# A change to a kernel

A Trainium2 kernel in raw Bass. Each change is traced through the code before it is run; then its result is given, and at the end why.

## The inputs

From the reference program:

~~~python
kernel_name = 'mk_vit_tower_postln_d2_tok_img512_r4_1fc5e0'
~~~

The reference program's inputs, by name, type and shape:

~~~text
x: float32 [32, 3, 96, 96]
L0_tok_W_main: float32 [64, 768]
L0_tok_b_main: float32 [64]
L0_tok_W_sx: float32 [16, 768]
L0_tok_b_sx: float32 [16]
L0_tok_W_sy: float32 [16, 768]
L0_tok_b_sy: float32 [16]
L0_tok_ln_g: float32 [128]
L0_tok_ln_b: float32 [128]
L0_attn_ke_w1: float32 [128, 128]
L0_attn_ke_b1: float32 [128]
L0_attn_ke_w2: float32 [128, 64]
L0_attn_ke_b2: float32 [64]
L0_attn_qe_w1: float32 [128, 128]
L0_attn_qe_b1: float32 [128]
L0_attn_qe_w2: float32 [128, 64]
L0_attn_qe_b2: float32 [64]
L0_attn_amp_w: float32 [128, 64]
L0_attn_amp_b: float32 [64]
L0_attn_v_w: float32 [128, 128]
L0_attn_v_b: float32 [128]
L0_attn_ln_g: float32 [128]
L0_attn_ln_b: float32 [128]
L0_attn_out_w: float32 [128, 128]
L0_attn_out_b: float32 [128]
L0_ffn_gamma: float32 [128]
L0_ffn_beta: float32 [128]
L0_ffn_Wd: float32 [64, 128, 128]
L0_ffn_spline_bases: float32 [64, 128, 16]
L0_ffn_spline_slopes: float32 [64, 128, 16]
L0_ffn_Wu: float32 [64, 128, 128]
L0_ffn_scale: float32 [64]
L1_attn_W_qkvb: float32 [1544, 128]
L1_attn_W_o: float32 [128, 512]
L1_attn_ln_g: float32 [128]
L1_attn_ln_b: float32 [128]
L1_ffn_gate_w: float32 [8, 128]
L1_ffn_w1: float32 [8, 512, 128]
L1_ffn_w2: float32 [8, 128, 512]
L1_ffn_w3: float32 [8, 512, 128]
L1_ffn_sw1: float32 [512, 128]
L1_ffn_sw2: float32 [128, 512]
~~~

## The kernel

This version passes the check below. Parts that the changes do not touch are left out, as marked.

~~~python
from contextlib import ExitStack
import concourse.bass as bass
from concourse import mybir
from concourse.alu_op_type import AluOpType as ALU
F32 = mybir.dt.float32
BF16 = mybir.dt.bfloat16
I32 = mybir.dt.int32
U8 = mybir.dt.uint8
ACT = mybir.ActivationFunctionType
X = mybir.AxisListType.X
D = 128
NIMG, NPATCH = 32, 36
TI = 11
PI = 3 * NPATCH
NI = TI * PI
NT = 9
N = NT * 128
IMG = 12 * 12
KF = 96
NBLK = (NIMG + 1) * IMG
CH = 396
EPS = 1e-5
# ... lines 23 to 25 left out
GRID = 16
NH, HD = 8, 64
INNER = 512
NOV = NT - 1
GRP = 4
TILES4 = [(0, 4), (4, 8), (8, 11)]
TILES9 = [(0, 4), (4, 8), (8, 9)]
CONST = [("ident", 128), ("maskimg", PI), ("maskN", 128), ("maskC", 128), ("maskS", 128), ("triS", 128), ("triI", 128),
         ("slot", N), ("tile_end", 8), ("expert1", E0), ("invnorm", 1), ("sin_scale", 1), ("sin_bias", 1), ("kcol", 1), ("k128", 1),
         ("slotcol", NT), ("keybias", E0), ("prefer", E1), ("one", 1)]
ROWS = ["tok_g", "tok_b", "v_b", "out_b", "l1_g", "l1_b"]
COLS = ["tok_bias", "ke_b1", "qe_b1", "ke_b2", "qe_b2", "amp_b", "ln_g", "ln_b", "gamma", "beta"]
def places():
    at, o = {}, 0
    for n, w in CONST:
        at[n] = (o, o + w)
        o += w
    return at, o
CAT, NCONST = places()
def vit_kernel(nc, A, out, stop=99, dbg=None):
    with ExitStack() as ctx:
        def sb(name, shape, dt=F32):
            return ctx.enter_context(nc.sbuf_tensor(name, shape, dt))
        cst = sb("cst", [128, NCONST])
        C = {n: cst[:, a:b] for n, (a, b) in CAT.items()}
        rows = sb("rows", [128, len(ROWS) * 128])
        R = {n: rows[:, i * 128:(i + 1) * 128] for i, n in enumerate(ROWS)}
# ... lines 53 to 60 left out
        regW = sb("regW", [128, 2 * E0 * 128])
# ... lines 62 to 68 left out
        qkvw = sb("qkvw", [128, 3 * 512 + 8])
        wo = sb("wo", [128, 4 * 128])
        B = [sb(f"B{i}", [128, NI if i < 4 else N + 128]) for i in range(6)]
        HA = sb("HA", [128, TI, 128])
        HB = sb("HB", [128, TI, 128])
# ... lines 74 to 100 left out
        def heads(t):
            return t[:, 0:NH * 128].rearrange("p (h f) -> p h f", h=NH)
# ... lines 103 to 107 left out
        xT = regW[:, 4096:4096 + N]
        rhs_v = [regW[:, a:a + 512].rearrange("p (h e) -> p h e", h=NH) for a in (15392, 5248)]
        delta = B[0][:, 0:NH * 65].rearrange("p (h e) -> p h e", h=NH)
        resid = B[0][:, 520:520 + 512].rearrange("p (h e) -> p h e", h=NH)
        nt, ct, smm, nn, n2 = (heads(B[i]) for i in range(1, 6))
        ww, n2t = heads(sb("ww", [128, NH * 128])), heads(sb("n2t", [128, NH * 128]))
        nt, ct, smm, ww = ([t, heads(regW[:, a:a + 1024])] for t, a in ((nt, 8192), (ct, 9216), (smm, 10240), (ww, 11264)))
        outT = n2t.rearrange("p h f -> p (h f)")[:, 0:512]
        ov_wd, ov_wu = (t.rearrange("p h f -> p (h f)") for t in (ww[0], n2t))
        sums = sb("sums", [128, 16])
        hscs = sb("hscs", [128, 2, 6, NH])
# ... lines 119 to 123 left out
        ps = ctx.enter_context(nc.psum_tensor("ps", [128, 4096], F32))
        def bank(b, n=512, p=128):
            return ps[0:p, b * 512:b * 512 + n]
        S = {}
        def sems(*names):
            for n in names:
                S[n] = ctx.enter_context(nc.semaphore(n))
# ... lines 131 to 136 left out
             "accs_copied", "hn_ready", "posrow_ready")
        sems("tab_split", "tab_ps", "tab_used", "mask_ready", "mask_used", "hs_ready", "h2_ready", "h2T_ready", "rows_used")
        sems("qk_ps", "v_ps", "relu_done", "vb_done", "prod_done", "ft_ps", "ft_done", "gram_ps", "nt_done", "gram_used", "beta_ps", "beta_done", "xT_ps", "xT_done",
             "n_ps", "n_done", "w_done", "n2_ps", "n2_done", "a_ps", "a_done", "n4_done", "x_ps", "x8_done", "e_ps",
             "d_done", "t_ps", "q_done", "o_ps", "o_done", "ot_ps", "ot_done", "y_ps", "y_done", "l1_step", "rv_done")
        sems("h3_ready", "h3T_ready", "gate_ps", "s1_ps", "s1_used", "sh_ps", "up_ps", "silu_done", "up_used", "g_done",
             "y1_ps", "y1_copied", "ov1_ready", "ffn_wd_used", "h3T_ps", "top_ready", "wtop_exp", "es_copied")
        block = ctx.enter_context(nc.Block())
        count = {}
        WG = (E0 + NOV) // GRP
        def window_starts(eng, a, n):
            return nc.values_load_multi_w_load_instructions(
                offs[0:1, a:a + n], engines=[eng.engine], min_val=0, max_val=N,
                skip_runtime_bounds_check_because="slots, from counts of the N tokens, or N for the padding")[1]
        def late_weights(eng, a, n, top):
            return nc.values_load_multi_w_load_instructions(
                ovx[0:1, a:a + n], engines=[eng.engine], min_val=0, max_val=top,
                skip_runtime_bounds_check_because="an expert's number times its width, zero for unused windows")[1]
        def post(ins, name):
            ins.then_inc(S[name], 1)
            count[name] = count.get(name, 0) + 1
        def done(eng, ins, name):
            post(ins, name)
            eng.wait_ge(S[name], count[name])
        J = {}
# ... lines 162 to 165 left out
        def job_bank(n):
            return ((n + 6) % 8) * 512
        PER = dict(qk_ps=1, v_ps=1, relu_done=1, vb_done=1, prod_done=1, ft_ps=8, ft_done=8, gram_ps=4,
                   nt_done=4, gram_used=4, n_ps=2, n_done=2, w_done=2, n2_ps=2, n2_done=2, a_ps=2, a_done=2, n4_done=2, x_ps=2,
                   x8_done=2, e_ps=8, d_done=8, t_ps=6, q_done=6, o_ps=2, o_done=2, ot_ps=1, ot_done=1, y_ps=1, y_done=1, rv_done=1)
        QK_BANK, V_BANK = 5, 7
        FT_BANK = [5, 6, 7, 6, 7, 6, 7, 6]
        GRAM_BANK = [5, 5, 5, 7]
        N_BANK, N2_BANK, A_BANK, X_BANK = [0, 1], [(2, 3), (4, 0)], [(1, 2), (3, 4)], [0, 1]
        E_BANK, T_BANK, O_BANK, OT_BANK, Y_BANK = [2, 3], [4, 0], [1, 4], 2, 3
        def wait_tile(eng, j):
            return lambda name, c: eng.wait_ge(S[name], j * PER[name] + c)
        @block.sync
        def _(sp):
            def load(dst, src, name):
                sp.dma_start(dst, src).then_inc(S[name], 16)
# ... lines 182 to 198 left out
            if stop > 3:
                sp.wait_ge(S["win_ps"], 2 * WG)
                for dst, n in ((w1, "w1"), (sw1, "sw1"), (sw2, "sw2")):
                    load(dst, A[n], "in_ffn")
                sp.wait_ge(S["y_done"], NT - 1)
                sp.wait_ge(S["v_ps"], NT)
                load(w3, A["w3"], "in_ffn2")
                load(w2, A["w2"], "in_ffn2")
            if stop < 5:
                for n, v in (("in_wd", 16), ("in_wu", 16), ("in_att", 16), ("in_tab", 32), ("in_qkv", 48)):
                    sp.wait_ge(S[n], v)
            if stop == 1:
                sp.wait_ge(S["h0_ready"], 1)
# ... lines 212 to 226 left out
        def _(pe):
            I = C["ident"]
# ... lines 229 to 243 left out
            def job(n):
                if n >= 8:
                    pe.wait_ge(S["job_used"], n - 7)
                return job_bank(n)
            def tiles_T(what, src, p, groups, w):
                for g, (a, b) in enumerate(groups):
                    o = job(J[what] + g)
                    for t in range(a, b):
                        last = nc.tensor.transpose(ps[:, o + (t - a) * w:o + (t - a) * w + w], src[0:p, t, :], I[0:p, 0:p])
                    post(last, "job_ps")
            def columns(what, w, src, ready):
                for g in range(3):
                    o = job(J[what] + g)
                    pe.wait_ge(S["job_used"], ready + g + 1)
                    post(nc.tensor.matmul(ps[:, o:o + CH], w, src[:, g * CH:(g + 1) * CH], start=True, stop=True), "job_ps")
            def att_w(i):
                return attw[:, i * 128:(i + 1) * 128]
# ... lines 261 to 332 left out
            def route(E, r, dup):
# ... lines 334 to 338 left out
                M = dup * E
# ... lines 340 to 376 left out
            def zero_acc():
                for b, (s, e) in enumerate(TILES9):
                    nc.tensor.matmul(bank(5 + b, (e - s) * 128), zb[:, 0:128], zb[:, 0:(e - s) * 128], start=True, stop=False,
                                     skip_group_check=True)
# ... lines 381 to 403 left out
            def columns_to_rows(r):
                for t in range(NT):
                    last = nc.tensor.transpose(ps[:, 1536 + t * 128:1536 + (t + 1) * 128], B[5][:, t * 128:(t + 1) * 128], I)
                post(last, "yT_ps")
# ... lines 408 to 438 left out
            def mm(o, lhsT, rhs, n=128):
                return nc.tensor.matmul(ps[:, o:o + n], lhsT, rhs, start=True, stop=True)
            def per_half(h, head):
                for i in range(4):
                    last = head(4 * h + i, i)
                return last
            def queries_keys_values(j):
                if j:
                    wait_tile(pe, j - 1)("gram_used", 3)
                x = xT[:, j * 128:(j + 1) * 128]
                mm(QK_BANK * 512, x, qkvw[:, 0:512], 512)
                mm(QK_BANK * 512 + 512, x, qkvw[:, 512:1024], 512).then_inc(S["qk_ps"], 1)
                if j:
                    wait_tile(pe, j - 1)("gram_used", 4)
                mm(V_BANK * 512, x, qkvw[:, 1024:1536], 512).then_inc(S["v_ps"], 1)
            def features_T(j, h):
                w = wait_tile(pe, j)
                if h == 0:
                    w("prod_done", 1)
                if h == 2:
                    w("vb_done", 1)
                if h >= 3:
                    w("ft_done", h - 1)
                for v in range(2):
                    for i, src in enumerate((8 + h, h)):
                        o = FT_BANK[h] * 512 + (v * 2 + i) * 128
                        last = nc.tensor.transpose(ps[:, o:o + 128], feat[:, v, src, :], I)
                last.then_inc(S["ft_ps"], 1)
            def gram(j, q):
                w = wait_tile(pe, j)
                w("ft_done", 2 * q + 2)
                if q in (1, 2):
                    w("gram_used", q)
                for i in range(2):
                    o = GRAM_BANK[q] * 512 + i * 256
                    for v in range(2):
                        last = nc.tensor.matmul(ps[:, o:o + 256], featT[:, 2 * q + i, v, 0:128], featT[:, 2 * q + i, v, :],
                                                start=(v == 0), stop=(v == 1))
                last.then_inc(S["gram_ps"], 1)
            def turn_n(j, h):
                wait_tile(pe, j)("gram_used", 2 * h + 2)
                per_half(h, lambda hd, i: nc.tensor.transpose(ps[:, N_BANK[h] * 512 + i * 128:N_BANK[h] * 512 + (i + 1) * 128],
                                                              nt[j % 2][:, hd, :], I)).then_inc(S["n_ps"], 1)
            def square(j, h):
                w = wait_tile(pe, j)
                w("n_done", h + 1)
                if h == 0 and j:
                    w("y_done", 0)
                a, b = N2_BANK[h]
                per_half(h, lambda hd, i: mm(a * 512 + i * 128, nn[:, hd, :], nt[j % 2][:, hd, :]))
                per_half(h, lambda hd, i: mm(b * 512 + i * 128, nt[j % 2][:, hd, :], nn[:, hd, :])).then_inc(S["n2_ps"], 1)
            def second_factor(j, h):
                w = wait_tile(pe, j)
                w("n2_done", h + 1)
                w("w_done", h + 1)
                a, b = A_BANK[h]
                per_half(h, lambda hd, i: mm(a * 512 + i * 128, n2[:, hd, :], ww[j % 2][:, hd, :]))
                per_half(h, lambda hd, i: mm(b * 512 + i * 128, n2t[:, hd, :], n2[:, hd, :])).then_inc(S["a_ps"], 1)
            def third_factor(j, h):
                w = wait_tile(pe, j)
                w("a_done", h + 1)
                w("n4_done", h + 1)
                per_half(h, lambda hd, i: mm(X_BANK[h] * 512 + i * 128, n2t[:, hd, :], ww[j % 2][:, hd, :])).then_inc(S["x_ps"], 1)
            def solve_first(j, h):
                w = wait_tile(pe, j)
                w("x8_done", h + 1)
                w("rv_done", 1)
                per_half(h, lambda hd, i: mm(E_BANK[h] * 512 + i * 64, nn[:, hd, :], rhs_v[j % 2][:, hd, :], 64)).then_inc(S["e_ps"], 1)
            def blocks_below(j, h, r):
                wait_tile(pe, j)("d_done", 2 * r + h + 1)
                per_half(h, lambda hd, i: mm(T_BANK[h] * 512 + i * 64, ct[j % 2][:, hd, :], delta[:, hd, 0:64], 64)).then_inc(S["t_ps"], 1)
            def solve_again(j, h, r):
                wait_tile(pe, j)("q_done", 2 * r + h + 1)
                per_half(h, lambda hd, i: mm(E_BANK[h] * 512 + i * 64, nn[:, hd, :], resid[:, hd, :], 64)).then_inc(S["e_ps"], 1)
            def outputs(j, h):
                wait_tile(pe, j)("d_done", 6 + h + 1)
                per_half(h, lambda hd, i: mm(O_BANK[h] * 512 + i * 65, smm[j % 2][:, hd, :], delta[:, hd, :], 65)).then_inc(S["o_ps"], 1)
            def outputs_T(j):
                wait_tile(pe, j)("o_done", 2)
                for i in range(4):
                    last = nc.tensor.transpose(ps[:, OT_BANK * 512 + i * 128:OT_BANK * 512 + i * 128 + 128],
                                               regA[:, 8704 + i * 128:8704 + i * 128 + 128], I)
                last.then_inc(S["ot_ps"], 1)
            def project(j):
                wait_tile(pe, j)("ot_done", 1)
                for i in range(4):
                    last = nc.tensor.matmul(ps[:, Y_BANK * 512:Y_BANK * 512 + 128], outT[:, i * 128:(i + 1) * 128],
                                            wo[:, i * 128:(i + 1) * 128], start=(i == 0), stop=(i == 3))
                last.then_inc(S["y_ps"], 1)
            def both(piece, *args):
                for h in range(2):
                    piece(args[0], h, *args[1:])
# ... lines 531 to 537 left out
                last = mm(1536 + t * NH, xT[:, t * 128:(t + 1) * 128], qkvw[:, 1536:1536 + NH], NH)
            last.then_inc(S["beta_ps"], 1)
            pe.wait_ge(S["beta_done"], 1)
            queries_keys_values(0)
            for h in range(NH):
                features_T(0, h)
                if h in (2, 4, 6):
                    gram(0, h // 2 - 1)
            gram(0, 3)
            for j in range(NT):
                f = j + 1 if j + 1 < NT else None
                both(turn_n, j)
                if f:
                    queries_keys_values(f)
                both(square, j)
                both(second_factor, j)
                both(third_factor, j)
                fill = iter([[(features_T, 0), (features_T, 1)], [(features_T, 2), (gram, 0)], [(features_T, 3)],
                             [(features_T, 4), (gram, 1)], [(features_T, 5)], [(features_T, 6), (gram, 2)], [(features_T, 7)],
                             [(gram, 3)]])
                def next_fill():
                    for piece, i in next(fill) if f else ():
                        piece(f, i)
                next_fill()
                both(solve_first, j)
                for r in range(3):
                    next_fill()
                    both(blocks_below, j, r)
                    next_fill()
                    both(solve_again, j, r)
                next_fill()
                both(outputs, j)
                outputs_T(j)
                project(j)
            if stop == 4:
                return
# ... lines 574 to 610 left out
            def down(k):
                pe.wait_ge(S["g_done"], k + 1)
                if k >= 2:
                    pe.wait_ge(S["y1_copied"], k - 1)
                for c in range(4):
                    wt = w2[:, k * INNER + c * 128:k * INNER + (c + 1) * 128] if k < E1 else ov1[:, k % 2, 2, c * 128:(c + 1) * 128]
                    last = nc.tensor.matmul(ps[:, 2048 + (k % 2) * 512:2176 + (k % 2) * 512], wt, gg[:, k % 2, c * 128:(c + 1) * 128],
                                            start=(c == 0), stop=(c == 3))
                post(last, "y1_ps")
# ... lines 620 to 635 left out
        def _(act):
# ... lines 637 to 641 left out
            def consume(n):
                act.wait_ge(S["job_ps"], n + 1)
                return job_bank(n)
            def columns(what, dst, func, **kw):
                for g in range(3):
                    o = consume(J[what] + g)
                    post(nc.scalar.activation(dst[:, g * CH:(g + 1) * CH], ps[:, o:o + CH], func, **kw), "job_used")
# ... lines 649 to 703 left out
            def posrow(r):
                act.wait_ge(S["rows_ps"], 2 * r + 2)
                post(nc.scalar.activation(B[3][:, 0:N], ps[:, 1536:1536 + N], ACT.Copy), "posrow_ready")
            def copy_windows(p):
                for g in range(WG):
                    at = window_starts(act, g * GRP, GRP)
                    act.wait_ge(S["win_ps"], p * WG + g + 1)
                    for i in range(GRP):
                        o = (g % 4) * 512 + i * 128
                        ins = nc.scalar.activation(B[5][:, bass.ds(at[i], 128)], ps[:, o:o + 128], ACT.Copy)
                        done(act, ins, "win_copied")
            def rows_out(r):
                act.wait_ge(S["yT_ps"], r + 1)
                post(nc.scalar.activation(HA[:, 0:NT, :], ps[:, 1536:1536 + N].rearrange("p (t d) -> p t d", d=128), ACT.Copy),
                     "accs_copied")
# ... lines 719 to 731 left out
            def relu_parts(j):
                w = wait_tile(act, j)
                w("qk_ps", 1)
                if j:
                    w("prod_done", 0)
                qk = ps[:, QK_BANK * 512:QK_BANK * 512 + 1024].rearrange("p (h e) -> p h e", h=16)
                nc.scalar.activation(relus[:, :, 2:66], qk, ACT.Relu)
                nc.scalar.activation(relus[:, :, 0:2], qk[:, :, 62:64], ACT.Relu, scale=-1.0)
                nc.scalar.activation(relus[:, :, 66:130], qk, ACT.Relu, scale=-1.0).then_inc(S["relu_done"], 1)
            def values(j):
                w = wait_tile(act, j)
                w("v_ps", 1)
                if j:
                    w("rv_done", 0)
                nc.scalar.activation(vals, ps[:, V_BANK * 512:(V_BANK + 1) * 512].rearrange("p (h e) -> p h e", h=NH),
                                     ACT.Copy).then_inc(S["vb_done"], 1)
            def features_T(j, h):
                wait_tile(act, j)("ft_ps", h + 1)
                o = FT_BANK[h] * 512
                nc.scalar.activation(featT[:, h, :, :], ps[:, o:o + 512].rearrange("p (v f) -> p v f", v=2), ACT.Copy).then_inc(S["ft_done"], 1)
            def evac(dst, bank_, h):
                return nc.scalar.activation(dst[:, 4 * h:4 * h + 4, :], bank(bank_).rearrange("p (h f) -> p h f", h=4), ACT.Copy)
            act.wait_ge(S["xT_ps"], 1)
            nc.scalar.activation(xT, ps[:, 0:N], ACT.Copy).then_inc(S["xT_done"], 1)
            act.wait_ge(S["beta_ps"], 1)
            nc.scalar.activation(beta[:], bank(3, NT * NH).rearrange("p (t h) -> p t h", h=NH), ACT.Sigmoid).then_inc(S["beta_done"], 1)
            relu_parts(0)
            values(0)
            for h in range(NH):
                features_T(0, h)
            for j in range(NT):
                f = j + 1 if j + 1 < NT else None
                w = wait_tile(act, j)
                for h in range(2):
                    w("n_ps", h + 1)
                    evac(nn, N_BANK[h], h).then_inc(S["n_done"], 1)
                if f:
                    relu_parts(f)
                    values(f)
                for h in range(2):
                    w("n2_ps", h + 1)
                    evac(n2t, N2_BANK[h][0], h)
                    evac(n2, N2_BANK[h][1], h).then_inc(S["n2_done"], 1)
                for h in range(2):
                    w("a_ps", h + 1)
                    evac(n2t, A_BANK[h][1], h).then_inc(S["n4_done"], 1)
                if f:
                    for h in range(NH):
                        features_T(f, h)
                w("ot_ps", 1)
                nc.scalar.activation(outT, bank(OT_BANK), ACT.Copy).then_inc(S["ot_done"], 1)
            if stop == 4:
                return
            act.wait_ge(S["h3T_ps"], 1)
            post(nc.scalar.activation(B[0][:, 0:N], ps[:, 0:N], ACT.Copy), "h3T_ready")
# ... lines 787 to 800 left out
            def silu(k):
                act.wait_ge(S["up_ps"], k + 1)
                if k >= 2:
                    act.wait_ge(S["g_done"], k - 1)
                post(nc.scalar.activation(sg[:, k % 2, :], ps[:, (k % 2) * 1024:(k % 2) * 1024 + 512], ACT.Silu), "silu_done")
            def result(k):
                if k % 4 == 0:
                    starts[:] = window_starts(act, k, 4)
                act.wait_ge(S["y1_ps"], k + 1)
                if k:
                    act.wait_ge(S["y1_copied"], k)
                post(nc.scalar.activation(B[5][:, bass.ds(starts[k % 4], 128)], ps[:, 2048 + (k % 2) * 512:2176 + (k % 2) * 512],
                                          ACT.Copy), "y1_copied")
# ... lines 814 to 820 left out
        def _(pool):
# ... lines 822 to 824 left out
            def inv_sqrt(n, p, t):
                pool.wait_ge(S["var_ready"], n)
                post(nc.gpsimd.tensor_tensor(rstd[0:p, 0:t], rstd[0:p, 0:t], mhalf[0:p, 0:t], ALU.pow), "rstd_ready")
# ... lines 828 to 850 left out
            inv_sqrt(5, 128, NT)
            if stop == 3:
                return
            for j in range(NT):
                for h in range(2):
                    wait_tile(pool, j)("nt_done", 2 * h + 2)
                    nc.gpsimd.tensor_tensor(ww[j % 2][:, 4 * h:4 * h + 4, :], C["ident"].unsqueeze(1).to_broadcast([128, 4, 128]),
                                            nt[j % 2][:, 4 * h:4 * h + 4, :], ALU.subtract).then_inc(S["w_done"], 1)
            inv_sqrt(6, 128, NT)
            inv_sqrt(7, 128, NT)
            if stop > 4:
# ... lines 862 to 873 left out
        def _(dve):
            def step(ins):
                done(dve, ins, "dve_step")
# ... lines 877 to 890 left out
            def over_tiles(row, p, t):
                return row[0:p, :].unsqueeze(1).to_broadcast([p, t, 128])
            def affine(buf, p, t, g, b, name):
                step(nc.vector.tensor_tensor(buf[0:p, 0:t, :], buf[0:p, 0:t, :], over_tiles(g, p, t), ALU.mult))
                done(dve, nc.vector.tensor_tensor(buf[0:p, 0:t, :], buf[0:p, 0:t, :], over_tiles(b, p, t), ALU.add), name)
# ... lines 896 to 919 left out
            def phase(i):
                dve.wait_ge(S["job_used"], J["w2k"] + 3 * i + 3)
                b = B[3 + i]
                done(dve, nc.vector.tensor_scalar(b[64:128, 0:NI], b[64:128, 0:NI], BELOW1, -BELOW1, ALU.min, ALU.max), "phase_held")
# ... lines 924 to 968 left out
            def sign(dst, src, tmp, times):
                step(nc.vector.tensor_scalar(tmp, src, 0.0, times, ALU.is_gt, ALU.mult))
                step(nc.vector.tensor_scalar(src, src, 0.0, times, ALU.is_lt, ALU.mult))
                step(nc.vector.tensor_tensor(dst, tmp, src, ALU.subtract))
# ... lines 973 to 984 left out
            def route(E, r, dup, weight):
                M = dup * E
# ... lines 987 to 1021 left out
            def perm_to(r):
                for j in range(NT):
                    n = r * 18 + j
                    if n >= 2:
                        dve.wait_ge(S["perm_used"], n - 1)
                    post(nc.vector.tensor_scalar(B[1 + j % 2][:, 0:N], C["slot"], pos[:, j:j + 1], None, ALU.is_equal), "perm_made")
            def perm_from(r):
                for s_ in range(NT):
                    n = r * 18 + 9 + s_
                    dve.wait_ge(S["perm_used"], n - 1)
                    post(nc.vector.tensor_scalar(B[1 + n % 2][:, 0:N], B[3][:, 0:N], C["slotcol"][:, s_:s_ + 1], None,
                                                 ALU.is_equal), "perm_made")
# ... lines 1034 to 1072 left out
            def own(ins):
                own_steps[0] += 1
                ins.then_inc(S["l1_step"], 1)
                dve.wait_ge(S["l1_step"], own_steps[0])
            def per_head(v, h, n):
                return v[:, 4 * h:4 * h + 4].unsqueeze(2).to_broadcast([128, 4, n])
            def products(j):
                wait_tile(dve, j)("relu_done", 1)
                qk = ps[:, QK_BANK * 512:QK_BANK * 512 + 1024].rearrange("p (h e) -> p h e", h=16)
                for v in range(2):
                    nc.vector.scalar_tensor_tensor(feat[:, v, :, 0:64], qk, 0.0, relus[:, :, 1 - v:65 - v], ALU.max, ALU.mult)
                    last = nc.vector.scalar_tensor_tensor(feat[:, v, :, 64:128], qk, 0.0, relus[:, :, 65 - v:129 - v], ALU.min, ALU.mult)
                last.then_inc(S["prod_done"], 1)
            def feature_sums(j, v):
                if v == 0:
                    wait_tile(dve, j)("prod_done", 1)
                return nc.vector.tensor_reduce(sums[:] if v == 0 else srow[:, 0:16], feat[:, v], X, ALU.add, apply_absolute_value=True)
            def head_scales(j):
                hsc = hscs[:, j % 2]
                own(nc.vector.tensor_tensor(sums[:], sums[:], srow[:, 0:16], ALU.add))
                sq, sk = sums[:, 0:8], sums[:, 8:16]
                own(nc.vector.reciprocal(hsc[:, 1, :], sk))
                own(nc.vector.tensor_tensor(hsc[:, 2, :], hsc[:, 1, :], hsc[:, 1, :], ALU.mult))
                nc.vector.tensor_scalar(hsc[:, 3, :], sq, 8.0 * EPS, None, ALU.mult)
                own(nc.vector.tensor_tensor(hsc[:, 2, :], hsc[:, 2, :], beta[:, j, :], ALU.mult))
                wait_tile(dve, j)("vb_done", 1)
                nc.vector.tensor_tensor(rhs_v[j % 2], vals, sk.unsqueeze(2).to_broadcast([128, NH, 64]), ALU.mult).then_inc(S["rv_done"], 1)
            def gram(j, q):
                wait_tile(dve, j)("gram_ps", q + 1)
                g = bank(GRAM_BANK[q]).rearrange("p (h f) -> p h f", h=2)
                two = slice(2 * q, 2 * q + 2)
                for i in range(2):
                    hd = 2 * q + i
                    last = nc.vector.scalar_tensor_tensor(nt[j % 2][:, hd, :], g[:, i, 0:128], hscs[:, j % 2, 2, hd:hd + 1],
                                                          C["maskN"], ALU.mult, ALU.mult)
                last.then_inc(S["nt_done"], 1)
                nc.vector.tensor_tensor(ct[j % 2][:, two, :], g[:, :, 0:128], C["maskC"].unsqueeze(1).to_broadcast([128, 2, 128]), ALU.mult)
                nc.vector.tensor_tensor(smm[j % 2][:, two, :], g[:, :, 128:256],
                                        C["maskS"].unsqueeze(1).to_broadcast([128, 2, 128]), ALU.mult).then_inc(S["gram_used"], 1)
            def plus_w(j, dst, bank_, h):
                return nc.vector.tensor_tensor(dst[:, 4 * h:4 * h + 4, :], bank(bank_).rearrange("p (h f) -> p h f", h=4),
                                               ww[j % 2][:, 4 * h:4 * h + 4, :], ALU.add)
            def scaled(j, n, h):
                wait_tile(dve, j)("e_ps", n + 1)
                e = bank(E_BANK[h], 256).rearrange("p (h e) -> p h e", h=4)
                nc.vector.tensor_tensor(delta[:, 4 * h:4 * h + 4, 0:64], e, per_head(hscs[:, j % 2, 2, :], h, 64), ALU.mult).then_inc(S["d_done"], 1)
            products(0)
            feature_sums(0, 0)
            own(feature_sums(0, 1))
            head_scales(0)
            for q in range(4):
                gram(0, q)
            for j in range(NT):
                f = j + 1 if j + 1 < NT else None
                w = wait_tile(dve, j)
                hsc = hscs[:, j % 2]
                if f:
                    products(f)
                for h in range(2):
                    w("a_ps", h + 1)
                    plus_w(j, ww[j % 2], A_BANK[h][0], h).then_inc(S["a_done"], 1)
                if f:
                    feature_sums(f, 0)
                for h in range(2):
                    w("x_ps", h + 1)
                    if h == 0:
                        w("a_done", 2)
                    plus_w(j, nn, X_BANK[h], h).then_inc(S["x8_done"], 1)
                nc.vector.tensor_copy(delta[:, :, 64], hsc[:, 1, :])
                if f:
                    own(feature_sums(f, 1))
                    head_scales(f)
                for h in range(2):
                    scaled(j, h, h)
                for r in range(3):
                    for h in range(2):
                        w("t_ps", 2 * r + h + 1)
                        if r == 0 and h == 0:
                            w("rv_done", 1)
                        t = bank(T_BANK[h], 256).rearrange("p (h e) -> p h e", h=4)
                        nc.vector.tensor_tensor(resid[:, 4 * h:4 * h + 4, :], rhs_v[j % 2][:, 4 * h:4 * h + 4, :], t, ALU.subtract).then_inc(S["q_done"], 1)
                    for h in range(2):
                        scaled(j, 2 + 2 * r + h, h)
                    if f:
                        gram(f, r)
                for h in range(2):
                    w("o_ps", h + 1)
                    o = bank(O_BANK[h], 260).rearrange("p (h e) -> p h e", h=4)
                    hs_ = slice(4 * h, 4 * h + 4)
                    own(nc.vector.scalar_tensor_tensor(hsc[:, 4, hs_], o[:, :, 64], 8.0, hsc[:, 3, hs_], ALU.mult, ALU.add))
                    own(nc.vector.reciprocal(hsc[:, 5, hs_], hsc[:, 4, hs_]))
                    nc.vector.tensor_tensor(outs[:, hs_, :], o[:, :, 0:64], per_head(hsc[:, 5, :], h, 64), ALU.mult).then_inc(S["o_done"], 1)
                if f:
                    gram(f, 3)
                w("y_ps", 1)
                nc.vector.tensor_tensor(HB[:, j, :], bank(Y_BANK, 128), HA[:, j, :], ALU.add).then_inc(S["y_done"], 1)
            dve.wait_ge(S["y_done"], NT)
            step(norm(HB, HB, 128, NT, 6))
            affine(HB, 128, NT, R["l1_g"], R["l1_b"], "dve_step")
# ... lines 1172 to 1204 left out
def pack(a):
# ... lines 1206 to 1212 left out
    def part(w, hy, hx, k):
        w = w.reshape(-1, 3, 2, 8, 2, 2, 4)
        return w[:, :, hy, :, hx, k, :].transpose(1, 2, 3, 0).reshape(KF, -1)
# ... lines 1216 to 1235 left out
    two = lambda v: np.concatenate([v, v], axis=-1)
# ... lines 1237 to 1258 left out
    c["ident"] = i == j
    c["maskimg"] = ((i // NPATCH == j // NPATCH) & (i <= j) & (i < PI))[:, :PI]
    c["maskN"] = (i // 8 == j // 8) & (i < j)
    c["maskC"] = (i // 32 == j // 32) & (i // 8 < j // 8)
    c["maskS"] = (i // 32 == j // 32) & (i <= j)
    c["triS"] = i < j
    c["triI"] = i <= j
# ... lines 1266 to 1280 left out
def kernel(**inputs):
# ... lines 1282 to 1286 left out
    A = {k: nc.dram_tensor(f"in_{k}", v.shape, F32, kind="ExternalInput").ap() for k, v in packed.items()}
    out = nc.dram_tensor("out", (128, NT, 128), F32, kind="ExternalOutput").ap()
# ... lines 1289 to 1292 left out
~~~

## The check

Each version is built for the chip and then run in the instruction-level simulator with its race detector on. The run must end, and the outputs must be finite and agree with the reference within bounds. A version can fail by a data race, a semaphore race, a deadlock, NaN or inf, wrong values, a read of memory that it has not written, or a refusal by the build. The simulator fills memory that was never written with NaN and refuses most reads of bytes that still belong to an earlier tile. The race detector takes semaphore waits and drains, with what follows from them, as order. Queue order serves between TensorE's matmuls and transposes, except in the row-tile case below; on another engine it does not order a compute instruction's write after an earlier compute instruction's read, whatever the distance. It also counts as data races, when nothing orders them, two engines on one PSUM bank and 32-partition quadrant, reads included; two matmuls from different row tiles of one tiling mode into one bank and quadrant; and two Pool instructions in which different Q7 cores both read or both write the same 16 partitions, the cores being counted from each operand's start partition. A wait on an engine's compute instruction covers its earlier compute instructions. Most reads of SBUF or PSUM bytes last written under another tensor's name are refused, padding included.

## Change 1, to the kernel above

~~~diff
--- before.py
+++ after.py
@@ -108,10 +108,12 @@
         xT = regW[:, 4096:4096 + N]
         rhs_v = [regW[:, a:a + 512].rearrange("p (h e) -> p h e", h=NH) for a in (15392, 5248)]
         delta = B[0][:, 0:NH * 65].rearrange("p (h e) -> p h e", h=NH)
-        resid = B[0][:, 520:520 + 512].rearrange("p (h e) -> p h e", h=NH)
+        first = B[0][:, 520:520 + 512].rearrange("p (h e) -> p h e", h=NH)
+        grams = regW[:, 5760:6784].rearrange("p (u h f) -> p u h f", u=2, h=2)
         nt, ct, smm, nn, n2 = (heads(B[i]) for i in range(1, 6))
         ww, n2t = heads(sb("ww", [128, NH * 128])), heads(sb("n2t", [128, NH * 128]))
         nt, ct, smm, ww = ([t, heads(regW[:, a:a + 1024])] for t, a in ((nt, 8192), (ct, 9216), (smm, 10240), (ww, 11264)))
+        below_T = n2
         outT = n2t.rearrange("p h f -> p (h f)")[:, 0:512]
         ov_wd, ov_wu = (t.rearrange("p h f -> p (h f)") for t in (ww[0], n2t))
         sums = sb("sums", [128, 16])
@@ -137,8 +139,8 @@
              "accs_copied", "hn_ready", "posrow_ready")
         sems("tab_split", "tab_ps", "tab_used", "mask_ready", "mask_used", "hs_ready", "h2_ready", "h2T_ready", "rows_used")
         sems("qk_ps", "v_ps", "relu_done", "vb_done", "prod_done", "ft_ps", "ft_done", "gram_ps", "nt_done", "gram_used", "beta_ps", "beta_done", "xT_ps", "xT_done",
-             "n_ps", "n_done", "w_done", "n2_ps", "n2_done", "a_ps", "a_done", "n4_done", "x_ps", "x8_done", "e_ps",
-             "d_done", "t_ps", "q_done", "o_ps", "o_done", "ot_ps", "ot_done", "y_ps", "y_done", "l1_step", "rv_done")
+             "n_ps", "n_done", "w_done", "n2_ps", "n2_done", "a_ps", "a_done", "n4_done", "x_ps", "x8_done", "e_ps", "m_ps", "m_done", "masks_done", "grams_copied", "e_done",
+             "d_done", "t_ps", "o_ps", "o_done", "ot_ps", "ot_done", "y_ps", "y_done", "l1_step", "rv_done", "scales_done")
         sems("h3_ready", "h3T_ready", "gate_ps", "s1_ps", "s1_used", "sh_ps", "up_ps", "silu_done", "up_used", "g_done",
              "y1_ps", "y1_copied", "ov1_ready", "ffn_wd_used", "h3T_ps", "top_ready", "wtop_exp", "es_copied")
         block = ctx.enter_context(nc.Block())
@@ -166,13 +168,14 @@
         def job_bank(n):
             return ((n + 6) % 8) * 512
         PER = dict(qk_ps=1, v_ps=1, relu_done=1, vb_done=1, prod_done=1, ft_ps=8, ft_done=8, gram_ps=4,
-                   nt_done=4, gram_used=4, n_ps=2, n_done=2, w_done=2, n2_ps=2, n2_done=2, a_ps=2, a_done=2, n4_done=2, x_ps=2,
-                   x8_done=2, e_ps=8, d_done=8, t_ps=6, q_done=6, o_ps=2, o_done=2, ot_ps=1, ot_done=1, y_ps=1, y_done=1, rv_done=1)
+                   nt_done=4, grams_copied=4, masks_done=4, n_ps=2, n_done=2, w_done=2, n2_ps=2, n2_done=2, a_ps=2, a_done=2,
+                   n4_done=2, x_ps=2, x8_done=2, m_ps=2, m_done=2, e_ps=2, e_done=2, t_ps=6, d_done=6, o_ps=2, o_done=2, ot_ps=1,
+                   ot_done=1, y_ps=1, y_done=1, rv_done=1, scales_done=1)
         QK_BANK, V_BANK = 5, 7
         FT_BANK = [5, 6, 7, 6, 7, 6, 7, 6]
         GRAM_BANK = [5, 5, 5, 7]
-        N_BANK, N2_BANK, A_BANK, X_BANK = [0, 1], [(2, 3), (4, 0)], [(1, 2), (3, 4)], [0, 1]
-        E_BANK, T_BANK, O_BANK, OT_BANK, Y_BANK = [2, 3], [4, 0], [1, 4], 2, 3
+        N_BANK, N2_BANK, A_BANK, X_BANK = [1, 3], [(2, 4), (0, 1)], [(3, 2), (4, 0)], [1, 3]
+        M_BANK, E_BANK, T_BANK, O_BANK, OT_BANK, Y_BANK = [2, 4], [0, 1], [3, 2, 4, 0, 1, 3], [2, 4], 1, 0
         def wait_tile(eng, j):
             return lambda name, c: eng.wait_ge(S[name], j * PER[name] + c)
         @block.sync
@@ -202,6 +205,7 @@
                     load(dst, A[n], "in_ffn")
                 sp.wait_ge(S["y_done"], NT - 1)
                 sp.wait_ge(S["v_ps"], NT)
+                sp.wait_ge(S["masks_done"], 4 * NT)
                 load(w3, A["w3"], "in_ffn2")
                 load(w2, A["w2"], "in_ffn2")
             if stop < 5:
@@ -442,15 +446,18 @@
                 for i in range(4):
                     last = head(4 * h + i, i)
                 return last
-            def queries_keys_values(j):
+            def gram_bank_free(j, q):
+                wait_tile(pe, j)("nt_done", q + 1)
+            def queries_keys(j):
                 if j:
-                    wait_tile(pe, j - 1)("gram_used", 3)
+                    gram_bank_free(j - 1, 2)
                 x = xT[:, j * 128:(j + 1) * 128]
                 mm(QK_BANK * 512, x, qkvw[:, 0:512], 512)
                 mm(QK_BANK * 512 + 512, x, qkvw[:, 512:1024], 512).then_inc(S["qk_ps"], 1)
+            def values(j):
                 if j:
-                    wait_tile(pe, j - 1)("gram_used", 4)
-                mm(V_BANK * 512, x, qkvw[:, 1024:1536], 512).then_inc(S["v_ps"], 1)
+                    gram_bank_free(j - 1, 3)
+                mm(V_BANK * 512, xT[:, j * 128:(j + 1) * 128], qkvw[:, 1024:1536], 512).then_inc(S["v_ps"], 1)
             def features_T(j, h):
                 w = wait_tile(pe, j)
                 if h == 0:
@@ -468,7 +475,7 @@
                 w = wait_tile(pe, j)
                 w("ft_done", 2 * q + 2)
                 if q in (1, 2):
-                    w("gram_used", q)
+                    gram_bank_free(j, q - 1)
                 for i in range(2):
                     o = GRAM_BANK[q] * 512 + i * 256
                     for v in range(2):
@@ -476,13 +483,13 @@
                                                 start=(v == 0), stop=(v == 1))
                 last.then_inc(S["gram_ps"], 1)
             def turn_n(j, h):
-                wait_tile(pe, j)("gram_used", 2 * h + 2)
+                wait_tile(pe, j)("nt_done", 2 * h + 2)
                 per_half(h, lambda hd, i: nc.tensor.transpose(ps[:, N_BANK[h] * 512 + i * 128:N_BANK[h] * 512 + (i + 1) * 128],
                                                               nt[j % 2][:, hd, :], I)).then_inc(S["n_ps"], 1)
             def square(j, h):
                 w = wait_tile(pe, j)
                 w("n_done", h + 1)
-                if h == 0 and j:
+                if h == 1 and j:
                     w("y_done", 0)
                 a, b = N2_BANK[h]
                 per_half(h, lambda hd, i: mm(a * 512 + i * 128, nn[:, hd, :], nt[j % 2][:, hd, :]))
@@ -499,19 +506,29 @@
                 w("a_done", h + 1)
                 w("n4_done", h + 1)
                 per_half(h, lambda hd, i: mm(X_BANK[h] * 512 + i * 128, n2t[:, hd, :], ww[j % 2][:, hd, :])).then_inc(S["x_ps"], 1)
+            def below(j, h):
+                w = wait_tile(pe, j)
+                w("x8_done", h + 1)
+                w("masks_done", 2 * h + 2)
+                per_half(h, lambda hd, i: mm(M_BANK[h] * 512 + i * 128, ct[j % 2][:, hd, :], nn[:, hd, :])).then_inc(S["m_ps"], 1)
             def solve_first(j, h):
                 w = wait_tile(pe, j)
                 w("x8_done", h + 1)
                 w("rv_done", 1)
                 per_half(h, lambda hd, i: mm(E_BANK[h] * 512 + i * 64, nn[:, hd, :], rhs_v[j % 2][:, hd, :], 64)).then_inc(S["e_ps"], 1)
-            def blocks_below(j, h, r):
-                wait_tile(pe, j)("d_done", 2 * r + h + 1)
-                per_half(h, lambda hd, i: mm(T_BANK[h] * 512 + i * 64, ct[j % 2][:, hd, :], delta[:, hd, 0:64], 64)).then_inc(S["t_ps"], 1)
-            def solve_again(j, h, r):
-                wait_tile(pe, j)("q_done", 2 * r + h + 1)
-                per_half(h, lambda hd, i: mm(E_BANK[h] * 512 + i * 64, nn[:, hd, :], resid[:, hd, :], 64)).then_inc(S["e_ps"], 1)
+            def substitute(j, h, r):
+                w = wait_tile(pe, j)
+                if r == 0:
+                    w("m_done", h + 1)
+                    w("e_done", h + 1)
+                else:
+                    w("d_done", 2 * r + h - 1)
+                known = first if r == 0 else delta
+                per_half(h, lambda hd, i: mm(T_BANK[2 * r + h] * 512 + i * 64, below_T[:, hd, :], known[:, hd, 0:64], 64)).then_inc(S["t_ps"], 1)
             def outputs(j, h):
-                wait_tile(pe, j)("d_done", 6 + h + 1)
+                w = wait_tile(pe, j)
+                w("scales_done", 1)
+                w("masks_done", 2 * h + 2)
                 per_half(h, lambda hd, i: mm(O_BANK[h] * 512 + i * 65, smm[j % 2][:, hd, :], delta[:, hd, :], 65)).then_inc(S["o_ps"], 1)
             def outputs_T(j):
                 wait_tile(pe, j)("o_done", 2)
@@ -538,35 +555,38 @@
                 last = mm(1536 + t * NH, xT[:, t * 128:(t + 1) * 128], qkvw[:, 1536:1536 + NH], NH)
             last.then_inc(S["beta_ps"], 1)
             pe.wait_ge(S["beta_done"], 1)
-            queries_keys_values(0)
+            def run(f, *pieces):
+                if f < NT:
+                    for piece, *i in pieces:
+                        piece(f, *i)
+            queries_keys(0)
+            values(0)
             for h in range(NH):
                 features_T(0, h)
                 if h in (2, 4, 6):
                     gram(0, h // 2 - 1)
             gram(0, 3)
+            queries_keys(1)
             for j in range(NT):
-                f = j + 1 if j + 1 < NT else None
+                f = j + 1
                 both(turn_n, j)
-                if f:
-                    queries_keys_values(f)
+                run(f, (values,))
                 both(square, j)
                 both(second_factor, j)
                 both(third_factor, j)
-                fill = iter([[(features_T, 0), (features_T, 1)], [(features_T, 2), (gram, 0)], [(features_T, 3)],
-                             [(features_T, 4), (gram, 1)], [(features_T, 5)], [(features_T, 6), (gram, 2)], [(features_T, 7)],
-                             [(gram, 3)]])
-                def next_fill():
-                    for piece, i in next(fill) if f else ():
-                        piece(f, i)
-                next_fill()
-                both(solve_first, j)
-                for r in range(3):
-                    next_fill()
-                    both(blocks_below, j, r)
-                    next_fill()
-                    both(solve_again, j, r)
-                next_fill()
+                run(f, (features_T, 0), (features_T, 1))
+                for h in range(2):
+                    below(j, h)
+                    solve_first(j, h)
+                run(f, (features_T, 2), (gram, 0), (features_T, 3), (features_T, 4))
+                both(substitute, j, 0)
+                run(f, (gram, 1), (features_T, 5))
+                both(substitute, j, 1)
+                run(f, (features_T, 6), (gram, 2))
+                both(substitute, j, 2)
+                run(f, (features_T, 7), (gram, 3))
                 both(outputs, j)
+                run(f + 1, (queries_keys,))
                 outputs_T(j)
                 project(j)
             if stop == 4:
@@ -755,18 +775,29 @@
             nc.scalar.activation(xT, ps[:, 0:N], ACT.Copy).then_inc(S["xT_done"], 1)
             act.wait_ge(S["beta_ps"], 1)
             nc.scalar.activation(beta[:], bank(3, NT * NH).rearrange("p (t h) -> p t h", h=NH), ACT.Sigmoid).then_inc(S["beta_done"], 1)
+            def copy_grams(j, q):
+                w = wait_tile(act, j)
+                w("gram_ps", q + 1)
+                if q >= 2:
+                    w("masks_done", q - 1)
+                elif j:
+                    wait_tile(act, j - 1)("masks_done", q + 3)
+                nc.scalar.activation(grams[:, q % 2], bank(GRAM_BANK[q]).rearrange("p (h f) -> p h f", h=2), ACT.Copy).then_inc(S["grams_copied"], 1)
             relu_parts(0)
             values(0)
             for h in range(NH):
                 features_T(0, h)
+                if h in (2, 4, 6):
+                    copy_grams(0, h // 2 - 1)
+            copy_grams(0, 3)
+            relu_parts(1)
             for j in range(NT):
-                f = j + 1 if j + 1 < NT else None
+                f = j + 1
                 w = wait_tile(act, j)
                 for h in range(2):
                     w("n_ps", h + 1)
                     evac(nn, N_BANK[h], h).then_inc(S["n_done"], 1)
-                if f:
-                    relu_parts(f)
+                if f < NT:
                     values(f)
                 for h in range(2):
                     w("n2_ps", h + 1)
@@ -775,11 +806,28 @@
                 for h in range(2):
                     w("a_ps", h + 1)
                     evac(n2t, A_BANK[h][1], h).then_inc(S["n4_done"], 1)
-                if f:
-                    for h in range(NH):
-                        features_T(f, h)
+                if f < NT:
+                    features_T(f, 0)
+                    features_T(f, 1)
+                for h in range(2):
+                    w("e_ps", h + 1)
+                    nc.scalar.activation(first[:, 4 * h:4 * h + 4, :], bank(E_BANK[h], 256).rearrange("p (h e) -> p h e", h=4),
+                                         ACT.Copy).then_inc(S["e_done"], 1)
+                if f < NT:
+                    features_T(f, 2)
+                    copy_grams(f, 0)
+                    features_T(f, 3)
+                    features_T(f, 4)
+                    copy_grams(f, 1)
+                    features_T(f, 5)
+                    features_T(f, 6)
+                    copy_grams(f, 2)
+                    features_T(f, 7)
+                    copy_grams(f, 3)
                 w("ot_ps", 1)
                 nc.scalar.activation(outT, bank(OT_BANK), ACT.Copy).then_inc(S["ot_done"], 1)
+                if f + 1 < NT:
+                    relu_parts(f + 1)
             if stop == 4:
                 return
             act.wait_ge(S["h3T_ps"], 1)
@@ -851,11 +899,26 @@
             inv_sqrt(5, 128, NT)
             if stop == 3:
                 return
+            def one_minus_n(j, h):
+                wait_tile(pool, j)("nt_done", 2 * h + 2)
+                nc.gpsimd.tensor_tensor(ww[j % 2][:, 4 * h:4 * h + 4, :], C["ident"].unsqueeze(1).to_broadcast([128, 4, 128]),
+                                        nt[j % 2][:, 4 * h:4 * h + 4, :], ALU.subtract).then_inc(S["w_done"], 1)
+            def gram_masks(j, q):
+                wait_tile(pool, j)("grams_copied", q + 1)
+                two = slice(2 * q, 2 * q + 2)
+                nc.gpsimd.tensor_tensor(ct[j % 2][:, two, :], grams[:, q % 2, :, 0:128],
+                                        C["maskC"].unsqueeze(1).to_broadcast([128, 2, 128]), ALU.mult)
+                nc.gpsimd.tensor_tensor(smm[j % 2][:, two, :], grams[:, q % 2, :, 128:256],
+                                        C["maskS"].unsqueeze(1).to_broadcast([128, 2, 128]), ALU.mult).then_inc(S["masks_done"], 1)
             for j in range(NT):
-                for h in range(2):
-                    wait_tile(pool, j)("nt_done", 2 * h + 2)
-                    nc.gpsimd.tensor_tensor(ww[j % 2][:, 4 * h:4 * h + 4, :], C["ident"].unsqueeze(1).to_broadcast([128, 4, 128]),
-                                            nt[j % 2][:, 4 * h:4 * h + 4, :], ALU.subtract).then_inc(S["w_done"], 1)
+                if j >= 2:
+                    wait_tile(pool, j - 2)("o_ps", 2)
+                gram_masks(j, 0)
+                gram_masks(j, 1)
+                one_minus_n(j, 0)
+                gram_masks(j, 2)
+                one_minus_n(j, 1)
+                gram_masks(j, 3)
             inv_sqrt(6, 128, NT)
             inv_sqrt(7, 128, NT)
             if stop > 4:
@@ -1098,24 +1161,16 @@
                 wait_tile(dve, j)("vb_done", 1)
                 nc.vector.tensor_tensor(rhs_v[j % 2], vals, sk.unsqueeze(2).to_broadcast([128, NH, 64]), ALU.mult).then_inc(S["rv_done"], 1)
             def gram(j, q):
-                wait_tile(dve, j)("gram_ps", q + 1)
+                wait_tile(dve, j)("grams_copied", q + 1)
                 g = bank(GRAM_BANK[q]).rearrange("p (h f) -> p h f", h=2)
-                two = slice(2 * q, 2 * q + 2)
                 for i in range(2):
                     hd = 2 * q + i
                     last = nc.vector.scalar_tensor_tensor(nt[j % 2][:, hd, :], g[:, i, 0:128], hscs[:, j % 2, 2, hd:hd + 1],
                                                           C["maskN"], ALU.mult, ALU.mult)
                 last.then_inc(S["nt_done"], 1)
-                nc.vector.tensor_tensor(ct[j % 2][:, two, :], g[:, :, 0:128], C["maskC"].unsqueeze(1).to_broadcast([128, 2, 128]), ALU.mult)
-                nc.vector.tensor_tensor(smm[j % 2][:, two, :], g[:, :, 128:256],
-                                        C["maskS"].unsqueeze(1).to_broadcast([128, 2, 128]), ALU.mult).then_inc(S["gram_used"], 1)
             def plus_w(j, dst, bank_, h):
                 return nc.vector.tensor_tensor(dst[:, 4 * h:4 * h + 4, :], bank(bank_).rearrange("p (h f) -> p h f", h=4),
                                                ww[j % 2][:, 4 * h:4 * h + 4, :], ALU.add)
-            def scaled(j, n, h):
-                wait_tile(dve, j)("e_ps", n + 1)
-                e = bank(E_BANK[h], 256).rearrange("p (h e) -> p h e", h=4)
-                nc.vector.tensor_tensor(delta[:, 4 * h:4 * h + 4, 0:64], e, per_head(hscs[:, j % 2, 2, :], h, 64), ALU.mult).then_inc(S["d_done"], 1)
             products(0)
             feature_sums(0, 0)
             own(feature_sums(0, 1))
@@ -1123,15 +1178,15 @@
             for q in range(4):
                 gram(0, q)
             for j in range(NT):
-                f = j + 1 if j + 1 < NT else None
+                f = j + 1
                 w = wait_tile(dve, j)
                 hsc = hscs[:, j % 2]
-                if f:
+                if f < NT:
                     products(f)
                 for h in range(2):
                     w("a_ps", h + 1)
                     plus_w(j, ww[j % 2], A_BANK[h][0], h).then_inc(S["a_done"], 1)
-                if f:
+                if f < NT:
                     feature_sums(f, 0)
                 for h in range(2):
                     w("x_ps", h + 1)
@@ -1139,22 +1194,29 @@
                         w("a_done", 2)
                     plus_w(j, nn, X_BANK[h], h).then_inc(S["x8_done"], 1)
                 nc.vector.tensor_copy(delta[:, :, 64], hsc[:, 1, :])
-                if f:
+                for h in range(2):
+                    w("m_ps", h + 1)
+                    nc.vector.tensor_tensor(below_T[:, 4 * h:4 * h + 4, :], bank(M_BANK[h]).rearrange("p (h f) -> p h f", h=4),
+                                            per_head(hsc[:, 2, :], h, 128), ALU.mult).then_inc(S["m_done"], 1)
+                if f < NT:
                     own(feature_sums(f, 1))
                     head_scales(f)
-                for h in range(2):
-                    scaled(j, h, h)
+                    gram(f, 0)
                 for r in range(3):
                     for h in range(2):
                         w("t_ps", 2 * r + h + 1)
-                        if r == 0 and h == 0:
-                            w("rv_done", 1)
-                        t = bank(T_BANK[h], 256).rearrange("p (h e) -> p h e", h=4)
-                        nc.vector.tensor_tensor(resid[:, 4 * h:4 * h + 4, :], rhs_v[j % 2][:, 4 * h:4 * h + 4, :], t, ALU.subtract).then_inc(S["q_done"], 1)
-                    for h in range(2):
-                        scaled(j, 2 + 2 * r + h, h)
-                    if f:
-                        gram(f, r)
+                        if r == 0:
+                            w("e_done", h + 1)
+                        nc.vector.tensor_tensor(delta[:, 4 * h:4 * h + 4, 0:64], first[:, 4 * h:4 * h + 4, :],
+                                                bank(T_BANK[2 * r + h], 256).rearrange("p (h e) -> p h e", h=4),
+                                                ALU.subtract).then_inc(S["d_done"], 1)
+                    if f < NT and r < 2:
+                        gram(f, r + 1)
+                w("d_done", 6)
+                nc.vector.tensor_tensor(delta[:, :, 0:64], delta[:, :, 0:64], hsc[:, 2, :].unsqueeze(2).to_broadcast([128, NH, 64]),
+                                        ALU.mult).then_inc(S["scales_done"], 1)
+                if f < NT:
+                    gram(f, 3)
                 for h in range(2):
                     w("o_ps", h + 1)
                     o = bank(O_BANK[h], 260).rearrange("p (h e) -> p h e", h=4)
@@ -1162,8 +1224,6 @@
                     own(nc.vector.scalar_tensor_tensor(hsc[:, 4, hs_], o[:, :, 64], 8.0, hsc[:, 3, hs_], ALU.mult, ALU.add))
                     own(nc.vector.reciprocal(hsc[:, 5, hs_], hsc[:, 4, hs_]))
                     nc.vector.tensor_tensor(outs[:, hs_, :], o[:, :, 0:64], per_head(hsc[:, 5, :], h, 64), ALU.mult).then_inc(S["o_done"], 1)
-                if f:
-                    gram(f, 3)
                 w("y_ps", 1)
                 nc.vector.tensor_tensor(HB[:, j, :], bank(Y_BANK, 128), HA[:, j, :], ALU.add).then_inc(S["y_done"], 1)
             dve.wait_ge(S["y_done"], NT)
@@ -1259,7 +1319,7 @@
     c["ident"] = i == j
     c["maskimg"] = ((i // NPATCH == j // NPATCH) & (i <= j) & (i < PI))[:, :PI]
     c["maskN"] = (i // 8 == j // 8) & (i < j)
-    c["maskC"] = (i // 32 == j // 32) & (i // 8 < j // 8)
+    c["maskC"] = (i // 32 == j // 32) & (i // 8 > j // 8)
     c["maskS"] = (i // 32 == j // 32) & (i <= j)
     c["triS"] = i < j
     c["triI"] = i <= j
~~~

### Trace

**Step 1. The hunks in order.**
- Views: `resid` becomes `first` at the same B[0] columns 520:1032. `grams` is new at regW 5760:6784. `below_T` aliases `n2` (B[5]).
- Semaphores: `q_done` goes; `m_ps, m_done, masks_done, grams_copied, e_done, scales_done` come. `PER` changes, with e_ps 2 and d_done 6.
- Banks: N [1,3], N2 [(2,4),(0,1)], A [(3,2),(4,0)], X [1,3], M [2,4], E [0,1], T [3,2,4,0,1,3], O [2,4], OT 1, Y 0.
- SP adds `masks_done >= 4*NT` before w3 and w2.
- PE: q/k and v projections are split, `below` and `substitute` replace the repeated solves, and q/k run two tiles ahead.
- ACT: `copy_grams`, a copy of E to `first`, and `relu_parts(f + 1)` at the tile's end.
- Pool: `gram_masks` writes ct and smm.
- DVE: `gram` writes nt only, `below_T` is scaled, three subtractions and one final scaling follow.
- `maskC` flips to `i // 8 > j // 8`.

**Step 2. Is the algebra the same?** Before, E' = nnᵀ(rhs − ctᵀ·s·E). The left half of a gram is K·Kᵀ, because `src` 8+h is placed first and serves both operands. It is symmetric, so the flipped mask gives the old ct transposed. `mm(..., ct, nn)` is then ct_old·nn, and `per_head(hsc[:, 2, :], h, 128)` scales its rows by s. As lhsT this yields nnᵀ·ct_oldᵀ·s·known. With `first` = nnᵀrhs, each pass is E' = first − P·E, three passes as before. The last op multiplies columns 0:64 by s and leaves column 64 as hsc[1]. The values agree.

**Step 3. Banks 0 to 4 on PE, middle tile j.**
- turn_n writes 1 and 3. OT (1) was drained by `ot_done` in project(j-1); T[5] (3) was drained before `scales_done`.
- square h=0 writes 2 and 4; both O reads were closed by `o_done` 2. square h=1 writes 0 and 1; bank 0 held Y and `w("y_done", 0)` asks for j, so y of j-1 is read; bank 1 is closed by n_done.
- second_factor h=0 writes 3 (n_done 2, already awaited by square h=1) and 2 (n2_done 1). h=1 writes 4 and 0 (n2_done 2).
- third_factor writes 1 (n2_done 2) and 3 (a_done 1).
- below h=0 writes 2 (n4_done 1); solve h=0 writes 0 (n4_done 2). below h=1 writes 4 (a_done 2); solve h=1 writes 1 (x8_done 1).
- substitute: 3 (x8_done 2), 2 (m_done 1), 4 (m_done 2), 0 (e_done 1), 1 (e_done 2), 3 again (`d_done` 3 covers T[0]).
- outputs 2 and 4 follow `scales_done`, after d_done 2 and 3. OT in 1 and Y in 0 follow likewise.

No reader shares a bank with a writer. ACT and DVE split A as banks 2, 0 against 3, 4.

**Step 4. Banks 5 to 7.** queries_keys(j+2) writes 5 and 6. Bank 5 needs gram(j+1,2) read by both engines: `nt_done` 3 covers DVE, and DVE itself waited for `grams_copied`, so ACT is covered too. Bank 6 held FT[7], and gram(j+1,3) already waited ft_done 8. values(f) writes 7 after nt_done(j,4). Within a tile, gram 1 waits nt_done 1 and features 3 to 7 each wait ft_done h-1, which drains the previous use of their bank.

**Step 5. Does products(f) overwrite feat too early?** It waits relu_done(f), which waits qk_ps(f). That matmul follows features_T(f-1,7) on PE. The Trainium skill's TensorE page says MATMULs complete in program order, so those reads are over. relus is guarded by prod_done >= f. The sums and hscs reuse is covered by later `own` waits, or for tile 0 through nt_done and a_ps.

**Step 6. Who guards grams?** copy q=2 waits masks_done 4j+1 and q=3 waits 4j+2. q=0 of tile j waits 4(j-1)+3, and q=1 waits 4(j-1)+4. Each value is exactly the last Pool read of that half. For j=0, q 0 and 1 need no wait. The region starts where the odd rhs_v ends (5248+512=5760) and ends below nt at 8192. The placement of w1, w2, w3, feat and featT is left out; the new SP wait covers all 36 mask reads before w3 and w2.

**Step 7. Pool's overwriting of ct, smm and ww.** Tile j waits o_ps (j-2)·2+2. PE's reads of these in tile j-2 precede that, and DVE's read of ww in `plus_w(j, nn...)` precedes x8_done, which PE awaited. GpSimd gets only SBUF operands (`grams`, masks), which matters since it cannot touch PSUM. All start at partition 0, so each core keeps to its own 16 partitions. For j=0, B[2] and B[3] had earlier users, reached through gram_ps and grams_copied.

**Step 8. Aliases and delta.** below_T h=0 is written after m_ps 1, later on PE than both second_factor reads of n2. ACT's next n2 write waits n2_ps(j+1), after every substitute. ACT's `first` write follows e_ps, after tile j-1's readers were awaited through o_ps. delta at r=1 h=0 waits t_ps 3, the PE read of its old value, and that matmul waited d_done 1. The final scaling waits d_done 6 as well as t_ps 6. Column 64's copy follows the earlier o_ps waits. DVE no longer reads rhs_v, so its dropped rv_done wait protects nothing left there.

**Step 9. Can the queues lock?**
- Start: PE gram(0,1) needs nt_done 1. DVE needs copy_grams(0,0), which ACT issues after features_T(0,2), in PE's order.
- Middle tile: DVE gram(f,0) precedes t_ps 1. Its matmul stands before substitute and needs only ft_done 2. ACT's e copies need solve_first, which needs x8_done, given before.
- gram(f,1), (f,2), (f,3) each need only passes already issued.
- Pool tile f waits o_ps(j-1), already posted. copy(f,3) needs masks(f,1), which precedes one_minus_n(f,0).
- below needs masks_done 4(j+1), whose nt_done(j,4) came in the previous tile.
- Last trips: at j=7, `run(9, ...)` does nothing and ACT skips relu_parts(9). At j=8, DVE, PE and ACT all skip f=9. qk_ps, relu_done and prod_done all end at 9.

**Step 10. Names and counts.** `q_done` has no remaining printed user. `gram_used` stays declared but is never incremented; no printed line waits on it, and omitted lines cannot be judged. Five more semaphores stand against the 256 on the core, of which some are reserved; the full total cannot be formed.

**Step 11. Weighing.** No printed line leads to a failure. The riskiest new access is the DVE nt read of a gram bank that ACT also reads, with PE reusing it; `wait_tile(dve, j)("grams_copied", q + 1)` with `gram_bank_free` closes it. What remains is regW layout in omitted lines. The forecast is a pass.

Verdict before the run: it passes the check (chance of passing: 88 in 100).

### Result

The version passed the check.

## Why change 1 passed

A near version failed with a data race:

~~~text
PsumBankConflict: PSUM bank conflict (core 0): Activation READ(ps) and the earlier DVE READ(ps) both use PSUM bank 5, partitions 0-31, and nothing orders them: the earlier instruction is DVE instruction #342 and engine Activation is only synchronized with DVE instructions through #332.
[cut]
~~~

From that version to this one:

~~~diff
--- before.py
+++ after.py
@@ -206,4 +206,5 @@
                 sp.wait_ge(S["y_done"], NT - 1)
                 sp.wait_ge(S["v_ps"], NT)
+                sp.wait_ge(S["masks_done"], 4 * NT)
                 load(w3, A["w3"], "in_ffn2")
                 load(w2, A["w2"], "in_ffn2")
@@ -448,5 +449,4 @@
             def gram_bank_free(j, q):
                 wait_tile(pe, j)("nt_done", q + 1)
-                wait_tile(pe, j)("grams_copied", q + 1)
             def queries_keys(j):
                 if j:
@@ -1162,5 +1162,5 @@
                 nc.vector.tensor_tensor(rhs_v[j % 2], vals, sk.unsqueeze(2).to_broadcast([128, NH, 64]), ALU.mult).then_inc(S["rv_done"], 1)
             def gram(j, q):
-                wait_tile(dve, j)("gram_ps", q + 1)
+                wait_tile(dve, j)("grams_copied", q + 1)
                 g = bank(GRAM_BANK[q]).rearrange("p (h f) -> p h f", h=2)
                 for i in range(2):
~~~

The easiest place to break is the read of a gram bank. In the starting kernel DVE alone read it. The change makes ACT read it too, in `copy_grams`, while DVE's `gram` reads the same bank for nt. The check counts two engines on one PSUM bank and quadrant as a race, reads included, and the Trainium skill's PSUM page measures the same for a ScalarE read with a VectorE read.

In the near version DVE waited only for `gram_ps`, as ACT does. One matmul increment released both readers, and the message shows it: an Activation read and an earlier DVE read of bank 5, with Activation ordered only through DVE #332 against #342. The pair is likely `copy_grams` and `gram`, since `GRAM_BANK` is 5 for three of four grams. Its extra PE wait for `grams_copied` only kept PE from refilling the bank; it put no order between the two readers.

Here `gram` begins with `wait_tile(dve, j)("grams_copied", q + 1)`, and ACT posts that on its copy, so DVE reads after ACT has finished. PE then needs only `nt_done` q+1 before reuse, because DVE's increment already lies behind ACT's. The chain stays acyclic: ACT's copy waits for PE and for Pool masks of earlier grams, and those Pool masks wait for ACT copies, not for this DVE read.

On a chip. No chip run of this version is shown, and a pass in the simulator leaves that open.

The trace in hindsight. The forecast was right. Step 4 decides it: "DVE itself waited for `grams_copied`, so ACT is covered too", and step 11 names that two-reader bank as the riskiest access. Step 4 uses the wait for PE's reuse; it never asks directly whether the two readers may overlap, which is what the near version failed on. Steps 6 and 10 left open the placement of w1, w2, featT and feat and the omitted uses of `gram_used`. The pass settles both for the simulator.

To carry over. When a change gives a PSUM bank a second reading engine, look for a wait between the two readers; a shared wait on the producer, or a wait by the next writer on both, does not order them.
